# A change to a kernel

A Trainium2 kernel in Tile. Each change is traced through the code before it is run; then its result is given, and at the end why.

## The inputs

The reference program's inputs, by name, type and shape:

~~~text
L0_attn_hidden_states: float32 [2, 1024, 512]
L0_attn_Wq: float32 [512, 1024]
L0_attn_Wk: float32 [512, 1024]
L0_attn_Wv: float32 [512, 2048]
L0_attn_Wg: float32 [512, 2048]
L0_attn_Ws: float32 [512, 1024]
L0_attn_Wo: float32 [2048, 512]
L0_attn_g_norm_weight: float32 [128]
L0_ffn_w_router: float32 [2, 512]
L0_ffn_w_fc: float32 [2, 2048, 512]
L0_ffn_w_proj: float32 [2, 512, 2048]
~~~

## The kernel

This version passes the check below. Parts that the changes do not touch are left out, as marked.

~~~python
from contextlib import ExitStack, nullcontext
import concourse.bass as bass
import concourse.tile as tile
from concourse.ap import dram_disjoint_views
from concourse import mybir
from concourse.bass import ts
from concourse.masks import make_identity
from concourse._compat import with_exitstack
F32 = mybir.dt.float32
AF = mybir.ActivationFunctionType
ALU = mybir.AluOpType
AX = mybir.AxisListType
P = 128
B, T, D = 2, 1024, 512
NT = B * T // P
# ... lines 16 to 20 left out
H, DK, DV, M = 16, 64, 128, 64
HG = 4
NG = H // HG
NPR = HG // 2
NC = T // P
EPS = 1e-5
NSLOT = 17 * P
REGION = NSLOT + P
# ... lines 29 to 51 left out
):
    nc = tc.nc
    PSUM = bass.MemoryType.PSUM
    const = ctx.enter_context(tc.tile_pool(name="const", bufs=1))
    large = ctx.enter_context(tc.tile_pool(name="large", bufs=11))
    sums = ctx.enter_context(tc.tile_pool(name="sums", bufs=6))
    wpool = ctx.enter_context(tc.tile_pool(name="wq", bufs=1))
    work = ctx.enter_context(tc.tile_pool(name="work", bufs=2))
    small = ctx.enter_context(tc.tile_pool(name="small", bufs=3))
    ps2 = ctx.enter_context(tc.tile_pool(name="ps2", bufs=2, space=PSUM))
    ps1 = ctx.enter_context(tc.tile_pool(name="ps1", bufs=1, space=PSUM))
    def token_rows(ph):
        return [large_tile([P, 4, ROW], f"x{ph}_{blk}") for blk in range(NBLK)]
    def large_tile(shape, name):
        return large.tile(shape, F32, tag="big", name=name)
    def sum_tile(shape, name):
        return sums.tile(shape, F32, tag="sum", name=name)
    rows = token_rows(0)
    wrow = wpool.tile([P, P, DC, NE], F32, tag="wq", name="wrow")
    for i in range(NT):
        (nc.scalar if i in (1, 3) else nc.sync).dma_start(
            out=rows[i // 4][:, i % 4, 0:D], in_=x_in[i]
        )
        if i == 1:
            nc.sync.dma_start(
                out=wrow.rearrange("p q c e -> p (q c e)"),
                in_=w_router.rearrange("q f -> (q f)").unsqueeze(0).to_broadcast([P, P * DC * NE]),
            )
    ident = const.tile([P, P], F32, tag="ident", name="ident")
# ... lines 81 to 103 stand in the diff
        wrow[:, :, :, 1].rearrange("p q c -> p c q"), ALU.subtract,
    )
    wd = wd.rearrange("p c q -> p (c q)")
    toki = const.tile([P, NT], mybir.dt.int32, tag="toki", name="toki")
    nc.gpsimd.iota(toki, pattern=[[P, NT]], base=0, channel_multiplier=1)
    tokid = const.tile([P, NT], F32, tag="tokid", name="tokid")
    nc.gpsimd.tensor_copy(tokid, toki)
    tili = const.tile([P, NT], mybir.dt.int32, tag="tili", name="tili")
    nc.gpsimd.iota(tili, pattern=[[P, NT]], base=0, channel_multiplier=0)
    tile0 = const.tile([P, NT], F32, tag="tile0", name="tile0")
    nc.gpsimd.tensor_copy(tile0, tili)
    def number_tokens(rows, blk, to):
        nc.gpsimd.tensor_copy(
            rows[blk][:, :, ROW - 1 : ROW].bitcast(mybir.dt.int32),
            toki[:, ts(to, 4)].unsqueeze(2),
        )
    for blk in range(NBLK):
        number_tokens(rows, blk, x1_block(blk))
    gn = const.tile([P, 1], F32, tag="gn", name="gn")
    nc.sync.dma_start(out=gn, in_=g_norm)
    gnh = const.tile([P, 1], F32, tag="gnh", name="gnh")
    nc.vector.tensor_scalar(gnh, gn, 0.5, None, ALU.mult)
    sk_st = const.tile([P, NPR, 2 * M], F32, tag="sk", name="sk")
    sv_st = const.tile([P, NPR, 2 * DV], F32, tag="sv", name="sv")
    nc.gpsimd.memset(sk_st, 0.0)
    nc.gpsimd.memset(sv_st, 0.0)
    sloti = work.tile([P, 2 * P], mybir.dt.int32, tag="e", name="sloti")
    nc.gpsimd.iota(sloti, pattern=[[1, 2 * P]], base=0, channel_multiplier=0)
    slot = work.tile([P, 2 * P], F32, tag="uT", name="slot")
    nc.gpsimd.tensor_copy(slot, sloti)
    xs = tc.dram_tile([NE * REGION, ROW], F32, name="xs")
    xs_views = dram_disjoint_views(xs, NT + NE)
    x1 = tc.dram_tile([NT * P, D], F32, name="x1")
# ... lines 137 to 142 stand in the diff
        nc.sync.dma_start(out=t, in_=src)
        return t
    def layernorm_T(src, rows, xT, b, ph):
        for blk in range(2 * b, 2 * b + 2):
            xT[blk] = large_tile([P, DC, 512], f"xnT{ph}_{blk}")
            for j in range(4):
                nm = f"{ph}_{blk}_{j}"
                xn = work.tile([P, D], F32, tag="xr", name=f"xr{nm}")
                if b == 0:
                    x = rows[blk][:, j, 0:D]
                else:
                    x = xn
                    nc.sync.dma_start(out=x, in_=src[ts(x1_block(blk) * 4 + j, P), :])
                st = small.tile([P, 6], F32, tag="bnst", name=f"bnst{nm}")
                nc.vector.bn_stats(st, x)
                mv = small.tile([P, 2], F32, tag="mv", name=f"mv{nm}")
                nc.vector.bn_aggr(mv, st)
                rstd = small.tile([P, 1], F32, tag="rstd", name=f"rstd{nm}")
# ... lines 161 to 166 stand in the diff
                nc.scalar.copy(xT[blk][:, :, ts(j, P)], tp)
                yield
    A_TAGS = ("kET", "v", "sg", "msk")
    OP_TAGS = ((ps2, "at"), (ps2, "at"), (ps1, "ok"), (ps1, "ov"))
    def small_t(shape, tag, name, dt=F32, bufs=2):
        return small.tile(shape, dt, tag=tag, name=name, bufs=bufs)
    def load_expert(src, e, ck, name):
        t = large_tile([P, src.shape[2]], name)
        nc.sync.dma_start(
            out=t, in_=src[bass.ds(e * NHQ + ck, 1), :, :].rearrange("o p f -> p (o f)")
        )
        return t
    class Mixture:
        def __init__(self, ph, plan, split):
            self.ph, self.rows, self.split = ph, None, split
            self.passes, self.groups = plan
            self.starts = [sum(self.passes[:j]) for j in range(NPASS)]
            self.e1 = small_t([P, NT], "e1", f"e1{ph}")
            self.run = small_t([P, NT], "run", f"run{ph}")
            self.before = small_t([P, NT], "bef", f"bef{ph}")
# ... lines 187 to 192 stand in the diff
            row = self.rows[i // 4][:, i % 4, :]
            st = small.tile([P, 6], F32, tag="bnst", name=f"bnst{nm}")
            V.bn_stats(st, row[:, 0:D])
            V.bn_aggr(row[:, D : D + 2], st)
            prod = work.tile([P, D], F32, tag="xr" if self.split else "sq", name=f"pr{nm}")
            V.scalar_tensor_tensor(
                prod, row[:, 0:D], row[:, D : D + 1], wd, ALU.subtract, ALU.mult,
# ... lines 200 to 206 stand in the diff
            V, ph, e1, run, before = nc.vector, self.ph, self.e1, self.run, self.before
            i0 = self.ranked
            g = slice(i0, i0 + n)
            rows = self.rows[i0 // 4][:, i0 % 4 : i0 % 4 + n, :]
            nm = f"{ph}_{i0}"
            V.tensor_scalar(e1[:, g].unsqueeze(2), rows[:, :, D + 2 : D + 3], 0.0, None, ALU.is_lt)
            V.tensor_tensor_scan(
                run[:, g], ones[:, 0:n], e1[:, g],
                run[:, i0 - 1 : i0] if i0 else 0.0, ALU.mult, ALU.add,
# ... lines 216 to 227 stand in the diff
            nc.scalar.activation(rstd, rstd, AF.Sqrt, bias=eps)
            V.reciprocal(rstd, rstd)
            for i in range(i0, i0 + n):
                nc.gpsimd.indirect_dma_start(
                    out=xs_views[i][:, :],
                    out_offset=bass.IndirectOffsetOnAxis(ap=self.pos[:, i : i + 1], axis=0),
                    in_=rows[:, i - i0, :],
                    in_offset=None,
                )
            self.ranked += n
        def count(self, name, *ns):
            total = ps1.tile([P, len(ns)], F32, tag="tr", name=f"{name}p{self.ph}")
            for i, n in enumerate(ns):
                nc.tensor.matmul(
                    total[:, i : i + 1], lhsT=ones, rhs=self.run[:, n - 1 : n],
# ... lines 243 to 245 left out
        def lead_pass(self):
            V, ph, own = nc.vector, self.ph, self.own
            half = self.passes[0] * P
            total = self.count("nl", self.ranked)
            tab = small_t([P, 2], "ltab", f"ltab{ph}", mybir.dt.int32)
            self.base = small_t([P, 1], "base", f"base{ph}")
            V.tensor_scalar(tab[:, 0:1], total, float(half), None, ALU.is_ge)
            V.tensor_scalar(self.base, total, float(half), float(REGION), ALU.is_ge, ALU.mult)
            V.tensor_copy(tab[:, 1:2], self.base)
# ... lines 255 to 258 left out
            load = lambda: load_expert(w_fc, self.ex[0], 0, f"wfc{ph}_0_0")
# ... lines 260 to 268 left out
        def pick(self):
# ... lines 270 to 273 left out
            for i in range(n):
                last = V.tensor_scalar(one[:, i, :], slot, rel[:, i : i + 1], None, ALU.is_equal)
            xT = large_tile([P, DC, s], "xsT_0")
            for half in range(2):
                pp = ps2.tile([P, 2, s], F32, tag="at", name=f"pick{half}")
# ... lines 279 to 368 left out
    def ffn(m, views):
# ... lines 370 to 399 left out
        def activate(h, hc, nm, psum=False):
# ... lines 401 to 403 left out
                r = work.tile([P, n], F32, tag="th", name=f"r{nm}")
# ... lines 405 to 408 left out
            at = work.tile([P, n], F32, tag=A_TAGS[hc], name=f"a{nm}", bufs=3)
# ... lines 410 to 415 left out
                hp = ps2.tile([P, n], F32, tag="pj", name=f"hp{nm}")
# ... lines 417 to 425 left out
        def token_sums(ps, xT):
            lo, hi = slice(0, 256), slice(256, 512)
            T = sum_tile([P, 3, 2, 256], f"T{ph}_{ps}")
# ... lines 429 to 438 left out
        def weight_sums(ps, ck, wfc):
# ... lines 440 to 442 left out
            a21 = w[:, 0, :, hi]
            G = nc.gpsimd
# ... lines 445 to 451 left out
        def output_sums(ps, ck, wp):
# ... lines 453 to 456 left out
            G = nc.gpsimd
# ... lines 458 to 464 left out
        def unit_sums(ps, ck, q, a):
# ... lines 466 to 477 left out
            V.tensor_tensor(S[1], S[0], a[q][:, lo], ALU.subtract)
            V.tensor_tensor(S[2], a[q][:, lo], a[q][:, hi], ALU.subtract)
            V.tensor_tensor(S[3], a[q + 2][:, lo], S[1], ALU.subtract)
            return S
        def flush():
            while late:
                late.pop(0)()
        def hidden_fast(ps, ck, xT, T, wfc, S, a, sums):
# ... lines 486 to 488 left out
            for q in range(2):
                nm = f"{ph}_{ps}_{ck}_{q}"
                first, second = ts(q, P), slice(256 + q * P, 256 + (q + 1) * P)
                U = ps2.tile([P, 256], F32, tag="pj", name=f"hU{nm}")
                V = ps2.tile([P, 256], F32, tag="pj", name=f"hV{nm}")
                C = ps1.tile([P, 256], F32, tag="st", name=f"hC{nm}")
                def product(bank, left, right, start):
                    for d in range(2):
                        m.mark = nc.tensor.matmul(
                            bank, lhsT=left[:, d, :], rhs=right[:, d, :],
                            start=start and d == 0, stop=d == 1, skip_group_check=True,
                        )
                def keep(name):
# ... lines 502 to 509 stand in the diff
                product(C, w[:, 1, :, first], xT[:, 2:4, lo], True)
                added = nc.vector.tensor_tensor(hA[:, lo], C, p1, ALU.add)
                with tc.issue_after(added.ins):
                    flush()
                yield
                product(U, S[1][:, :, first], T[1], False)
                u2 = keep("e")
                yield
                product(U, S[2][:, :, first], T[2], False)
                u3 = keep("uT")
                nc.vector.tensor_tensor(hB[:, hi], V, u3, ALU.add)
                yield
                product(U, w[:, 1, :, second], T[3], False)
                nc.scalar.copy(hB[:, lo], U)
                a[q + 2] = activate(hB, q + 2, nm + "b")
                yield
                product(V, S[3][:, :, first], xT[:, 2:4, hi], False)
                nc.vector.tensor_tensor(hA[:, hi], V, u2, ALU.add)
                a[q] = activate(hA, q, nm + "a")
                late.append(lambda q=q: sums.append(unit_sums(ps, ck, q, a)))
        def send(ps, j, raw):
            tok = raw[:, j, ROW - 1 : ROW].bitcast(mybir.dt.int32)
            to, most = views[m.starts[ps] + j], NT * P - 1
            if m.split and ps == NPASS - 1:
                to, most = to[0:T, :], T - 1
            nc.gpsimd.indirect_dma_start(
                out=to,
# ... lines 537 to 542 left out
        def project_fast(ps, ck, a, S, wp, R, p, raw):
# ... lines 544 to 549 left out
                p["sum"] = large_tile([P, 4, 2, 256], f"osum_{nm}")
            acc = p["sum"]
            def product(bank, left, right, first, last):
                for t in range(2):
                    for q in range(2):
                        nc.tensor.matmul(
                            bank[:, t, :], lhsT=left(q)[:, ts(t, P)], rhs=right(q),
                            start=first and q == 0 and (t == 0 or last),
                            stop=last and q == 1, skip_group_check=True,
                        )
                        yield
            def keep(i, left, right):
                yield from product(p[i], left, right, ck == 0, ck == NHQ - 1)
            def add(i, left, right):
                bank = ps2.tile([P, 2, 256], F32, tag="at", name=f"oa{i}_{nm}")
                yield from product(bank, left, right, True, True)
                if ck == 0:
                    nc.scalar.copy(acc[:, i], bank)
                else:
                    nc.vector.tensor_tensor(acc[:, i], bank, acc[:, i], ALU.add)
# ... lines 570 to 578 left out
            u3 = work.tile([P, 2, 256], F32, tag="th", name=f"ou3{ph}_{ps}")
# ... lines 580 to 597 left out
        def project(ps, ck, a, wp, ops, raw):
            for j in range(PASSES[ps]):
                if ck == 0:
                    pool, tag = OP_TAGS[j]
                    ops.append(pool.tile([P, D], F32, tag=tag, name=f"op{ph}_{ps}_{j}"))
                for hc in range(HQ // P):
                    nc.tensor.matmul(
                        ops[j], lhsT=a[hc][:, ts(j, P)], rhs=wp[:, ts(hc, D)],
                        start=(ck == 0 and hc == 0), stop=(ck == NHQ - 1 and hc == HQ // P - 1),
                    )
                    yield
                if ck == NHQ - 1:
                    y = raw[:, j, 0:D]
                    nc.vector.scalar_tensor_tensor(
                        y, ops[j], weight[ps][:, j : j + 1], y, ALU.mult, ALU.add
                    )
                    send(ps, j, raw)
# ... lines 615 to 693 left out
        for _ in pending:
# ... lines 695 to 700 left out
    class Attention:
        def __init__(self, ph):
            self.ph, self.rows, self.xT = ph, [None] * NBLK, [None] * NBLK
            self.vg, self.ks, self.q, self.o = {}, {}, {}, {}
            self.pe = None
        def norm(self, b):
            return layernorm_T(x1, self.rows, self.xT, b, self.ph)
        def load_rows(self, blk):
            self.rows[blk] = large_tile([P, 4, ROW], f"x{self.ph}_{blk}")
            for j in range(4):
                nc.sync.dma_start(
                    out=self.rows[blk][:, j, 0:D], in_=x1[ts(x1_block(blk) * 4 + j, P), :]
                )
            number_tokens(self.rows, blk, blk)
        def weight_sums(self):
            G = nc.gpsimd
            def sums(b11, b12, b21, b22, T):
                G.tensor_tensor(T[:, 0], b12, b11, ALU.subtract)
                yield
                G.tensor_tensor(T[:, 1], b22, T[:, 0], ALU.subtract)
                yield
                G.tensor_tensor(b12, b22, b12, ALU.subtract)
                yield
                G.tensor_tensor(T[:, 2], b21, T[:, 1], ALU.subtract)
                yield
            def store(to, T, t3):
                nc.sync.dma_start(out=to[:, 0:2], in_=T[:, 0:2])
# ... lines 728 to 736 stand in the diff
                        out=w[:, 2 * i : 2 * i + 2, :],
                        in_=src[g].rearrange("p (k d n) -> p k d n", k=2, d=2)[:, :, d, :],
# ... lines 739 to 746 stand in the diff
                    parts = w[:, 0], w[:, 2], w[:, 1], w[:, 3]
                    to = vg_sums[g].rearrange("p (t d n) -> p t d n", t=4, d=2)[:, :, d, :]
                    T = sum_tile([P, 3, 512], f"G{g}_{d}")
# ... lines 750 to 762 stand in the diff
            nm = f"{b}_{g}"
            sums = vg_sums[g].rearrange("p (h t d n) -> p h t d n", h=2, t=2, d=2)
            T = []
            wv = load_w(w_v[g], f"wv{nm}").rearrange("p (k d n) -> p k d n", k=2, d=2)
            for h in range(2):
                T.append(large_tile([P, 2, 2, 512], f"vgT{h}_{nm}"))
                nc.sync.dma_start(out=T[h], in_=sums[:, h])
                if h == 0:
                    b22 = sum_tile([P, 2, 512], f"wg{nm}")
                    nc.sync.dma_start(
# ... lines 773 to 793 stand in the diff
        def on_pe(op, *args, **kw):
            with tc.issue_after(att.pe.ins) if att.pe else nullcontext():
                att.pe = op(*args, **kw)
        def product(bank, left, right, start):
            for d in range(2):
                on_pe(
                    nc.tensor.matmul,
                    bank, lhsT=left[:, d], rhs=right[:, d],
                    start=start and d == 0, stop=d == 1, skip_group_check=True,
                )
        def halves(u):
            x = xT[u.blk]
            t0, t1 = (ts(v.c % 4, P) for v in (u, units[u.n + 1]))
            return x[:, 0:2, t0], x[:, 2:4, t0], x[:, 0:2, t1], x[:, 2:4, t1]
        def token_sums(u):
            a11, a12, a21, a22 = halves(u)
            u.S = S = sum_tile([P, 4, 2, P], f"X{u.nm}")
            V = nc.vector
            V.tensor_tensor(S[:, 0], a21, a22, ALU.add)
            V.tensor_tensor(S[:, 1], S[:, 0], a11, ALU.subtract)
            V.tensor_tensor(S[:, 2], a11, a21, ALU.subtract)
            V.tensor_tensor(S[:, 3], a12, S[:, 1], ALU.subtract)
        def values_gates(u):
            pair = u, units[u.n + 1]
            B11, B21, B22, T1, T2, T3, T4 = att.vg[u.b, u.g]
            a11, a12, a21, a22 = halves(u)
            U = ps1.tile([P, 512], F32, tag="ok", name=f"U{u.nm}")
            def keep(bank, tag, name):
                t = work.tile([P, 512], F32, tag=tag, name=f"{name}{u.nm}")
                nc.scalar.copy(t, bank)
                return t
            def out(tag, v):
                return work.tile([P, 512], F32, tag=tag, name=f"{tag}{v.nm}", bufs=3)
            def gate(v, bank, other):
                v.sg = out("sg", v)
                nc.vector.tensor_tensor(v.sg, bank, other, ALU.add)
                th = work.tile([P, HG * DV], F32, tag="th", name=f"th{v.nm}")
                nc.scalar.activation(th, v.sg, AF.Tanh, scale=0.5)
                nc.vector.scalar_tensor_tensor(v.sg, th, 1.0, v.sg, ALU.add, ALU.mult)
            product(U, a11, B11, True)
            p1 = keep(U, "th", "p1")
            token_sums(u)
            yield
            C = ps2.tile([P, 512], F32, tag="pj", name=f"C{u.nm}")
            product(C, a12, B21, True)
            u.v = out("v", u)
            nc.vector.tensor_tensor(u.v, C, p1, ALU.add)
            yield
            V = ps2.tile([P, 512], F32, tag="pj", name=f"V{u.nm}")
            product(V, u.S[:, 0], T1, True)
            p5 = keep(V, "th", "p5")
            product(U, u.S[:, 1], T2, False)
            u2 = keep(U, "xr", "u2")
            yield
            product(V, u.S[:, 3], B22, False)
            gate(u, V, u2)
            yield
            product(U, u.S[:, 2], T3, False)
            gate(pair[1], U, p5)
            yield
            product(U, a22, T4, False)
            pair[1].v = out("v", pair[1])
# ... lines 856 to 898 stand in the diff
                return
            u.qT = work.tile([P, NPR, 512], F32, tag="qT", name=f"qT{u.nm}")
            for pr in range(NPR):
                pj = ps2.tile([P, 512], F32, tag="pj", name=f"pq{u.nm}_{pr}")
                for dc in range(DC):
                    c0 = dc * HG * DK + pr * P
                    on_pe(
                    nc.tensor.matmul,
                        pj, lhsT=att.q[u.b, u.g][:, c0 : c0 + P], rhs=xT[u.blk][:, dc, :],
                        start=(dc == 0), stop=(dc == DC - 1),
                    )
                nc.scalar.mul(u.qT[:, pr, :], pj, DK ** -0.5)
        def transpose_keys_slots(u):
            tp = ps1.tile([P, 2 * NPR, P], F32, tag="tr", name=f"tk{u.nm}")
            for pr in range(NPR):
                on_pe(nc.tensor.transpose, tp[:, pr, :], u.k[:, ts(pr, P)], ident)
                on_pe(nc.tensor.transpose, tp[:, NPR + pr, :], u.E[:, ts(pr, P)], ident)
            u.kET = work.tile([P, 2 * NPR, P], F32, tag="kET", name=f"kET{u.nm}", bufs=3)
            nc.scalar.copy(u.kET, tp)
        def masked_products(u, name, lT, rT):
            m = work.tile([P, HG, P], F32, tag="msk", name=f"{name}{u.nm}", bufs=3)
            for j in range(2):
                r = slice(j * 64, (j + 1) * 64)
                pp = ps2.tile([P, NPR, P], F32, tag="at", name=f"{name}p{u.nm}_{j}")
                for pr in range(NPR):
                    on_pe(
                    nc.tensor.matmul,
# ... lines 926 to 932 stand in the diff
                u, "A", u.kET[:, 0:NPR, :], u.qT[:, :, ts(u.c % 4, P)]
            )
        def running_sum(u, prev):
            u.CT = work.tile([P, NPR, P], F32, tag="CT", name=f"CT{u.nm}")
            for pr in range(NPR):
                nc.vector.tensor_tensor_scan(
                    u.CT[:, pr, :], ones, u.kET[:, NPR + pr, :],
                    prev.CT[:, pr, P - 1 : P] if u.c else 0.0, ALU.mult, ALU.add,
                )
            u.rC = work.tile([P, NPR, P], F32, tag="rC", name=f"rC{u.nm}")
            nc.vector.reciprocal(u.rC, u.CT)
        def slot_scores(u):
            op = ps2.tile([P, NPR, P], F32, tag="at", name=f"ok{u.nm}")
            for pr in range(NPR if u.c else 0):
                on_pe(
                    nc.tensor.matmul, op[:, pr, :], lhsT=sk_st[:, pr, :],
                    rhs=u.qT[:, pr, ts(u.c % 4, P)], start=(pr == 0), stop=False,
                    skip_group_check=True,
                )
            for pr in range(NPR):
                for j in range(2):
                    on_pe(
                        nc.tensor.matmul, op[j * M : (j + 1) * M, pr, :],
                        lhsT=u.E[:, ts(2 * pr + j, M)], rhs=u.A[:, j * NPR + pr, :],
                        start=(u.c == 0), stop=True, skip_group_check=True,
                    )
            u.sT = work.tile([P, NPR, P], F32, tag="sT", name=f"sT{u.nm}", bufs=1)
# ... lines 960 to 1001 left out
        def outputs(u):
            op = ps1.tile([P, HG, DV], F32, tag="ov", name=f"ov{u.nm}")
# ... lines 1004 to 1023 left out
            sg = u.sg.rearrange("p (h v) -> p h v", h=HG)
            u.gated = then.gated = nc.gpsimd.tensor_tensor(sg, sg, ms.to_broadcast([P, HG, DV]), ALU.mult)
            u.og = work.tile([P, HG, DV], F32, tag="og", name=f"og{u.nm}")
            nc.vector.tensor_tensor(u.og, op, sg, ALU.mult)
        def value_state_products(u):
            if u.c == NC - 1:
                return
            u.svp = ps1.tile([P, NPR, DV], F32, tag="st", name=f"svp{u.nm}")
            for h in range(HG):
                j = h % 2
                on_pe(
                    nc.tensor.matmul, u.svp[j * M : (j + 1) * M, h // 2, :],
                    lhsT=u.E[:, ts(h, M)], rhs=u.v[:, ts(h, DV)], start=True, stop=True,
                )
        def update_value_state(u):
            if u.c == NC - 1:
                return
            for j in range(2):
                r, v = slice(j * M, (j + 1) * M), ts(j, DV)
                st = sv_st[r, :, v]
                if u.c == 0:
                    nc.vector.tensor_copy(st, u.svp[r, :, :])
                else:
                    nc.vector.tensor_tensor(st, u.svp[r, :, :], st, ALU.add)
        def transpose_out(u):
            tp = ps1.tile([P, HG, P], F32, tag="tr", name=f"to{u.nm}")
            for h in range(HG):
# ... lines 1051 to 1069 stand in the diff
                for c in range(NC):
                    u = Unit()
                    u.g, u.b, u.c = g, b, c
                    u.i = b * NC + c
                    u.blk = u.i // 4
                    u.nm = f"_{g}_{u.i}"
                    u.n = len(units)
# ... lines 1077 to 1083 stand in the diff
                ahead = values_gates(units[i + 1])
            if ahead is not None:
# ... lines 1086 to 1143 stand in the diff
                        att.load_queries(v.b, v.g)
                    elif cur.c == 5:
# ... lines 1146 to 1159 stand in the diff
    first_mixture.rows = rows
    for i in range(FIRST[1][0]):
        first_mixture.feed()
    first_mixture.lead_pass()
    norm = att.norm(0)
    weight_steps, done = att.weight_sums(), 0
    for ps, ck in ffn(first_mixture, x1_views):
        if ps == NPASS - 1 and ck >= 2 and att.rows[ck - 2] is None:
            att.load_rows(ck - 2)
# ... lines 1169 to 1179 stand in the diff
        pass
    last_steps = ffn(last_mixture, out_views)
    attention(att, last_mixture, last_steps, weight_steps)
    for _ in last_steps:
        pass
def kernel(**inputs):
    import numpy as np
    import concourse.bacc as bacc
    from concourse.bass_utils import run_bass_kernel_spmd
    a = {k.removeprefix("L0_"): np.asarray(v) for k, v in inputs.items()}
# ... lines 1190 to 1192 left out
    proj = a["ffn_w_proj"].reshape(NE, D, NHQ, HQ // P, P).transpose(0, 2, 4, 3, 1)
    ks = np.concatenate(
        [columns(a["attn_Wk"], HG * DK), columns(a["attn_Ws"], HG * M)], axis=3
    )
    laid = {
        "x": a["attn_hidden_states"].reshape(NT, P, D),
        "w_fc": fc.reshape(NE * NHQ, P, DC * HQ),
        "w_proj": proj.reshape(NE * NHQ, P, HQ // P * D),
        "w_router": a["ffn_w_router"].reshape(NE, DC, P).transpose(2, 1, 0).reshape(P, DC * NE),
        "w_q": columns(a["attn_Wq"], HG * DK).reshape(NG, P, -1),
        "w_ks": ks.reshape(NG, P, -1),
        "w_v": columns(a["attn_Wv"], HG * DV).reshape(NG, P, -1),
        "w_g": columns(a["attn_Wg"], HG * DV).reshape(NG, P, -1),
        "w_o": a["attn_Wo"].reshape(NG, HG, DV, D).transpose(0, 2, 1, 3).reshape(NG, P, -1),
# ... lines 1207 to 1216 left out
    args.append(nc.dram_tensor("out_0_dram", (NT, P, D), F32, kind="ExternalOutput").ap())
# ... lines 1218 to 1221 left out
~~~

## The check

Each version is built for the chip and then run in the instruction-level simulator with its race detector on. The run must end, and the outputs must be finite and agree with the reference within bounds. A version can fail by a data race, a semaphore race, a deadlock, NaN or inf, wrong values, a read of memory that it has not written, or a refusal by the build. The simulator fills memory that was never written with NaN and refuses most reads of bytes that still belong to an earlier tile. Tile gives a tile its slot at its first write; tiles of one tag take their slots in the order in which the code first writes them, while other ready work may be reordered; a deadlock over slots is found when the kernel is built.

## Change 1, to the kernel above

~~~diff
--- before.py
+++ after.py
@@ -81,23 +81,20 @@
     make_identity(nc, ident)
     ones = const.tile([P, P], F32, tag="ones", name="ones")
     nc.gpsimd.memset(ones, 1.0)
-    causal = const.tile([P, NPR, P], F32, tag="causal", name="causal")
-    for h in range(NPR):
-        nc.gpsimd.affine_select(
-            out=causal[:, h, :],
-            in_=ones,
-            pattern=[[1, P]],
-            compare_op=ALU.is_ge,
-            fill=0.0,
-            base=0,
-            channel_multiplier=-1,
-        )
+    causal = const.tile([P, 1, P], F32, tag="causal", name="causal")
+    nc.gpsimd.affine_select(
+        out=causal[:, 0, :],
+        in_=ones,
+        pattern=[[1, P]],
+        compare_op=ALU.is_ge,
+        fill=0.0,
+        base=0,
+        channel_multiplier=-1,
+    )
     eps = const.tile([P, 1], F32, tag="eps", name="eps")
     nc.gpsimd.memset(eps, EPS)
     warm = const.tile([P, 1], F32, tag="warm", name="warm")
     nc.scalar.activation(warm, eps, AF.Sqrt)
-    strict = const.tile([P, P], F32, tag="strict", name="strict")
-    nc.gpsimd.tensor_tensor(strict, causal[:, 0, :], ident, ALU.subtract)
     wd = const.tile([P, DC, P], F32, tag="wd", name="wd")
     nc.vector.tensor_tensor(
         wd, wrow[:, :, :, 0].rearrange("p q c -> p c q"),
@@ -137,6 +134,7 @@
     x1_views = dram_disjoint_views(x1, NSLOT // P)
     out_views = dram_disjoint_views(out.rearrange("n p d -> (n p) d"), NSLOT // P)
     vg_sums = [tc.dram_tile([P, 2 * 4 * 512], F32, name=f"vgs{g}") for g in range(NG)]
+    o_sums = [tc.dram_tile([P, 2 * 4 * 256], F32, name=f"os{g}") for g in range(NG)]
     ks_sums = [tc.dram_tile([P, 2 * 4 * 256], F32, name=f"kss{g}") for g in range(NG)]
     def load_w(src, name):
         t = large_tile([P, src.shape[1]], name)
@@ -161,6 +159,7 @@
                 nc.scalar.activation(rstd, mv[:, 1:2], AF.Sqrt, bias=eps)
                 nc.vector.reciprocal(rstd, rstd)
                 nc.vector.tensor_scalar(xn, x, mv[:, 0:1], rstd, ALU.subtract, ALU.mult)
+                yield
                 tp = ps1.tile([P, DC, P], F32, tag="tr", name=f"ln{nm}")
                 for dc in range(DC):
                     nc.tensor.transpose(tp[:, dc, :], xn[:, ts(dc, P)], ident)
@@ -187,6 +186,7 @@
             self.pos = small_t([P, NT], "pos", f"pos{ph}", mybir.dt.int32)
             self.own = small_t([P, NPASS], "own", f"own{ph}")
             self.seen = self.ranked = self.done = 0
+            self.deferred = not split
         def feed(self):
             V, i = nc.vector, self.seen
             nm = f"{self.ph}_{i}"
@@ -200,7 +200,10 @@
                 accum_out=row[:, D + 2 : D + 3],
             )
             self.seen += 1
-            if self.seen == self.ranked + self.groups[self.done]:
+            if not self.deferred:
+                self.settle()
+        def settle(self):
+            while self.done < len(self.groups) and self.seen >= self.ranked + self.groups[self.done]:
                 self.rank(self.groups[self.done])
                 self.done += 1
         def rank(self, n):
@@ -216,12 +219,13 @@
             )
             V.tensor_tensor(before[:, g], run[:, g], e1[:, g], ALU.subtract)
             rp = ps1.tile([P, NT], F32, tag="st", name=f"rp{nm}")
-            nc.tensor.matmul(rp[:, 0:n], lhsT=strict, rhs=e1[:, g], start=True, stop=False)
+            nc.tensor.matmul(rp[:, 0:n], lhsT=causal[:, 0, :], rhs=e1[:, g], start=True, stop=False)
             nc.tensor.matmul(rp[:, 0:n], lhsT=ones, rhs=before[:, g], start=False, stop=True)
             r0 = self.r0 = small_t([P, n], "r0", f"r0{nm}")
             r1 = self.r1 = small_t([P, n], "r1", f"r1{nm}")
-            V.tensor_tensor(r0, tokid[:, g], rp[:, 0:n], ALU.subtract)
-            V.scalar_tensor_tensor(r1, rp[:, 0:n], float(REGION), r0, ALU.add, ALU.subtract)
+            V.tensor_tensor(r0, tokid[:, g], e1[:, g], ALU.add)
+            V.tensor_tensor(r0, r0, rp[:, 0:n], ALU.subtract)
+            V.scalar_tensor_tensor(r1, rp[:, 0:n], float(REGION - 1), r0, ALU.add, ALU.subtract)
             V.tensor_tensor(r1, r1, e1[:, g], ALU.mult)
             V.tensor_tensor(self.pos[:, g], r0, r1, ALU.add)
             rstd = rows[:, :, D + 1 : D + 2]
@@ -502,8 +506,8 @@
                     t = work.tile([P, 256], F32, tag=name, name=f"{name}{nm}")
                     nc.scalar.copy(t, U)
                     return t
-                hA = work.tile([P, 512], F32, tag="oT", name=f"hA{nm}")
-                hB = work.tile([P, 512], F32, tag="oT", name=f"hB{nm}")
+                hA = work.tile([P, 512], F32, tag="xr", name=f"hA{nm}")
+                hB = work.tile([P, 512], F32, tag="th", name=f"hB{nm}")
                 product(U, w[:, 0, :, first], xT[:, 0:2, lo], True)
                 p1 = keep("rC")
                 product(V, S[0][:, :, first], T[0], True)
@@ -728,9 +732,9 @@
                 nc.sync.dma_start(out=to[:, 2], in_=t3)
                 nc.sync.dma_start(out=to[:, 3], in_=T[:, 2])
             def load(j):
-                g, d = j // 3, j % 3
-                if d == 2:
-                    return load_w(w_ks[g], f"kw{g}")
+                g, d = j // 4, j % 4
+                if d >= 2:
+                    return load_w((w_ks, w_o)[d - 2][g], f"kw{g}_{d}")
                 w = large_tile([P, 4, 512], f"gw{g}_{d}")
                 for i, src in enumerate((w_v, w_g)):
                     nc.sync.dma_start(
@@ -739,8 +743,8 @@
                     )
                 return w
             w = None
-            for j in range(3 * NG):
-                g, d = j // 3, j % 3
+            for j in range(4 * NG):
+                g, d = j // 4, j % 4
                 if w is None:
                     w = load(j)
                 if d < 2:
@@ -750,13 +754,13 @@
                 else:
                     w = w.rearrange("p (k d n c) -> p k d n c", k=2, d=2, n=2)
                     parts = w[:, 0, :, 0], w[:, 0, :, 1], w[:, 1, :, 0], w[:, 1, :, 1]
-                    to = ks_sums[g].rearrange("p (t d c) -> p t d c", t=4, d=2)
-                    T = sum_tile([P, 3, 2, 256], f"K{g}")
+                    to = (ks_sums, o_sums)[d - 2][g].rearrange("p (t d c) -> p t d c", t=4, d=2)
+                    T = sum_tile([P, 3, 2, 256], f"K{g}_{d}")
                 for i, _ in enumerate(sums(*parts, T)):
                     if i == 3:
                         store(to, T, parts[1])
                     if i == 1:
-                        ahead = load(j + 1) if j != 2 and j + 1 < 3 * NG else None
+                        ahead = load(j + 1) if j != 3 and j + 1 < 4 * NG else None
                     yield
                 w = ahead
         def load_values_gates(self, b, g):
@@ -773,21 +777,22 @@
                         out=b22, in_=w_g[g].rearrange("p (k d n) -> p k d n", k=2, d=2)[:, 1]
                     )
             self.vg[b, g] = wv[:, 0], wv[:, 1], b22, T[0][:, 0], T[0][:, 1], T[1][:, 0], T[1][:, 1]
-        def load_keys_slots(self, b, g):
-            nm = f"{b}_{g}"
-            w = w_ks[g].rearrange("p (k d n c) -> p k d n c", k=2, d=2, n=2)
-            B = sum_tile([P, 3, 2, 256], f"wks{nm}")
+        def load_halves(self, src, sums, name):
+            w = src.rearrange("p (k d n c) -> p k d n c", k=2, d=2, n=2)
+            B = sum_tile([P, 3, 2, 256], f"w{name}")
             for k in range(2):
                 nc.sync.dma_start(out=B[:, k], in_=w[:, k, :, 0])
-            T = large_tile([P, 4, 2, 256], f"ksT{nm}")
-            nc.sync.dma_start(out=T, in_=ks_sums[g].rearrange("p (t d c) -> p t d c", t=4, d=2))
+            T = large_tile([P, 4, 2, 256], f"T{name}")
+            nc.sync.dma_start(out=T, in_=sums.rearrange("p (t d c) -> p t d c", t=4, d=2))
             nc.sync.dma_start(out=B[:, 2], in_=w[:, 1, :, 1])
-            self.ks[b, g] = B[:, 0], B[:, 1], B[:, 2], T[:, 0], T[:, 1], T[:, 2], T[:, 3]
+            return B[:, 0], B[:, 1], B[:, 2], T[:, 0], T[:, 1], T[:, 2], T[:, 3]
+        def load_keys_slots(self, b, g):
+            self.ks[b, g] = self.load_halves(w_ks[g], ks_sums[g], f"ks{b}_{g}")
         def load_queries(self, b, g):
             self.q[b, g] = wpool.tile([P, DC * HG * DK], F32, tag="wq", name=f"wq{b}_{g}")
             nc.sync.dma_start(out=self.q[b, g], in_=w_q[g])
         def load_outputs(self, b, g):
-            self.o[b, g] = load_w(w_o[g], f"wo{b}_{g}")
+            self.o[b, g] = self.load_halves(w_o[g], o_sums[g], f"o{b}_{g}")
     def attention(att, then, then_steps, weight_steps):
         rows, xT = att.rows, att.xT
         then.rows = rows
@@ -856,43 +861,88 @@
             nc.scalar.copy(pair[1].v, U)
             yield
         def keys_slots(u):
-            pair = u, units[u.n + 1]
+            w = units[u.n + 1]
             B11, B21, B22, T1, T2, T3, T4 = att.ks[u.b, u.g]
             a11, a12, a21, a22 = halves(u)
             bank = ps2.tile([P, 2, 256], F32, tag="pj", name=f"kU{u.nm}")
             U, V = bank[:, 0], bank[:, 1]
-            def keep(bank, tag):
-                t = work.tile([P, 256], F32, tag=tag, name=f"{tag}{u.nm}", bufs=1)
-                nc.scalar.copy(t, bank)
-                return t
             def key(v):
                 v.k = work.tile([P, HG * DK], F32, tag="k", name=f"k{v.nm}")
                 return v.k
-            def slot(v, bank, other):
+            def slot(v):
                 v.E = work.tile([P, HG * M], F32, tag="E", name=f"E{v.nm}", bufs=3)
-                nc.vector.tensor_tensor(v.E, bank, other, ALU.add)
+                return v.E
+            def exp(v, bank):
+                nc.vector.tensor_tensor(v.E, bank, v.E, ALU.add)
                 nc.vector.tensor_scalar(v.E, v.E, -32.0, 32.0, ALU.max, ALU.min)
                 nc.scalar.activation(v.E, v.E, AF.Exp)
+            product(V, a12, B21, True)
+            nc.scalar.copy(key(u), V)
+            yield
             product(U, a11, B11, True)
-            p1 = keep(U, "kp")
-            C = ps2.tile([P, 256], F32, tag="pj", name=f"kC{u.nm}")
-            product(C, a12, B21, True)
-            nc.vector.tensor_tensor(key(u), C, p1, ALU.add)
+            nc.vector.tensor_tensor(u.k, U, u.k, ALU.add)
+            yield
+            product(U, u.S[:, 1], T2, False)
+            nc.scalar.copy(slot(u), U)
             yield
             product(V, u.S[:, 0], T1, False)
-            p5 = keep(V, "kv")
-            product(U, u.S[:, 1], T2, False)
-            u2 = keep(U, "ku")
+            nc.scalar.copy(slot(w), V)
             yield
             product(V, u.S[:, 3], B22, False)
-            slot(u, V, u2)
+            exp(u, V)
             yield
             product(U, u.S[:, 2], T3, False)
-            slot(pair[1], U, p5)
+            exp(w, U)
             yield
             product(U, a22, T4, False)
-            nc.scalar.copy(key(pair[1]), U)
-            yield
+            nc.scalar.copy(key(w), U)
+            yield
+        def project_out(u):
+            w = units[u.n + 1]
+            B11, B21, B22, T1, T2, T3, T4 = att.o[u.b, u.g]
+            V, nm = nc.vector, f"o{u.nm}"
+            last = u.n >= n - 4
+            bank = (ps1 if last else ps2).tile([P, 2, 256], F32, tag="ok" if last else "pj", name=f"po{nm}")
+            def add(i, v, k):
+                x = rows[v.blk][:, v.c % 4, ts(k, 256)]
+                V.tensor_tensor(x, bank[:, i], x, ALU.add)
+            a11, a12 = u.oT[:, 0:2], u.oT[:, 2:4]
+            product(bank[:, 1], a12, B21, True)
+            add(1, u, 0)
+            yield
+            product(bank[:, 0], a11, B11, True)
+            add(0, u, 0)
+            yield
+            a21, a22 = w.oT[:, 0:2], w.oT[:, 2:4]
+            product(bank[:, 0], w.S[:, 1], T2, False)
+            add(0, u, 1)
+            yield
+            product(bank[:, 1], w.S[:, 0], T1, False)
+            add(1, w, 1)
+            yield
+            product(bank[:, 1], w.S[:, 3], B22, False)
+            add(1, u, 1)
+            feed(u)
+            yield
+            product(bank[:, 0], w.S[:, 2], T3, False)
+            add(0, w, 1)
+            yield
+            product(bank[:, 0], a22, T4, False)
+            add(0, w, 0)
+            feed(w)
+            yield
+        def out_sums(u, w):
+            a11, a12 = u.oT[:, 0:2], u.oT[:, 2:4]
+            a21, a22 = w.oT[:, 0:2], w.oT[:, 2:4]
+            w.S = S = work.tile([P, 4, 2, P], F32, tag="so", name=f"so{w.nm}", bufs=1)
+            V = nc.vector
+            V.tensor_tensor(S[:, 0], a21, a22, ALU.add)
+            V.tensor_tensor(S[:, 1], S[:, 0], a11, ALU.subtract)
+            V.tensor_tensor(S[:, 3], a12, S[:, 1], ALU.subtract)
+            V.tensor_tensor(S[:, 2], a11, a21, ALU.subtract)
+        def feed(u):
+            if u.g == NG - 1:
+                then.feed()
         def queries(u, prev):
             if u.c % 4:
                 u.qT = prev.qT
@@ -926,7 +976,7 @@
                         pp[:, pr, :], lhsT=lT[r, pr, :], rhs=rT[r, pr, :],
                         start=True, stop=True,
                     )
-                nc.vector.tensor_tensor(m[:, ts(j, NPR), :], pp, causal[:, 0:NPR, :], ALU.mult)
+                nc.vector.tensor_tensor(m[:, ts(j, NPR), :], pp, causal.to_broadcast([P, NPR, P]), ALU.mult)
             return m
         def scores(u):
             u.A = masked_products(
@@ -1051,19 +1101,6 @@
                 on_pe(nc.tensor.transpose, tp[:, h, :], u.og[:, h, :], ident)
             u.oT = work.tile([P, HG, P], F32, tag="oT", name=f"oT{u.nm}")
             nc.scalar.activation(u.oT, tp, AF.Copy, scale=gnh)
-        def project_out(u):
-            tag = "at" if u.i >= NT - 3 and u.g == NG - 1 else "pj"
-            pj = ps2.tile([P, D], F32, tag=tag, name=f"po{u.nm}")
-            for h in range(HG):
-                on_pe(
-                    nc.tensor.matmul,
-                    pj, lhsT=u.oT[:, h, :], rhs=att.o[u.b, u.g][:, ts(h, D)],
-                    start=(h == 0), stop=(h == HG - 1),
-                )
-            x = rows[u.blk][:, u.c % 4, 0:D]
-            nc.vector.tensor_tensor(x, pj, x, ALU.add)
-            if u.g == NG - 1:
-                then.feed()
         units = []
         for b in range(B):
             for g in range(NG):
@@ -1077,7 +1114,7 @@
                     units.append(u)
         n = len(units)
         norm = att.norm(1)
-        ahead = keys = None
+        ahead = keys = outs = None
         def project_ahead(i):
             nonlocal ahead
             if ahead is None and i % 2 and i + 1 < n:
@@ -1086,58 +1123,76 @@
                 next(ahead)
         for _ in range(4):
             project_ahead(-1)
-        for i in range(n + 2):
+        for i in range(n + 3):
             cur = units[i] if i < n else None
             mid = units[i - 1] if 1 <= i <= n else None
-            old = units[i - 2] if i >= 2 else None
-            def project(even, odd):
-                if i >= n - 1:
+            old = units[i - 2] if 2 <= i < n + 2 else None
+            def project(even, odd, last=0):
+                for _ in range(last if i >= n - 1 else 0):
                     next(then_steps)
-                for step in (odd if i % 2 else even) if cur else "":
-                    if step == "v":
+                for step in odd if i % 2 else even:
+                    if step == "o":
+                        if outs:
+                            next(outs)
+                    elif not cur:
+                        pass
+                    elif step == "v":
                         project_ahead(i)
                     else:
                         next(keys)
             if cur and i % 2 == 0:
                 keys = keys_slots(cur)
-            project("k", "v")
+            project("kok", "vo", 1)
             if mid:
                 slot_scores(mid)
-            project("k", "v")
+            project("kok", "v")
+            if i == n + 2:
+                break
             if old:
                 transpose_out(old)
+                if i % 2:
+                    out_sums(units[i - 3], old)
             if mid:
                 slot_softmax(mid)
-            project("kvk", "v")
+            project("kvk", "v", 1)
             if mid:
                 transpose_u(mid)
                 update_key_state(mid)
-            project("k", "v")
+            project("vk", "ov", 1)
+            with tc.issue_after(att.pe.ins):
+                then.settle()
             if mid:
                 slot_weights(mid)
                 value_state_products(mid)
-            project("v", "")
+            if cur:
+                transpose_keys_slots(cur)
+                running_sum(cur, mid)
+                queries(cur, mid)
+            project("", "o")
             if cur and i % 2 == 0:
                 ahead = None
             if mid:
                 outputs(mid)
                 update_value_state(mid)
-                if mid.b == 0 and mid.c < 6 and mid.g < NG - 1:
+                if mid.b == 0 and mid.g < NG - 1:
                     with tc.issue_after(mid.gated.ins):
                         next(weight_steps)
                         next(weight_steps)
             if cur:
-                transpose_keys_slots(cur)
-                running_sum(cur, mid)
-                queries(cur, mid)
-            if old:
-                project_out(old)
+                scores(cur)
+            if old and i % 2 == 0:
+                outs = project_out(old)
+            project("o", "o")
             if cur:
-                scores(cur)
-                if cur.g == NG - 1 and cur.b == 0:
+                if (cur.b, cur.g) == (0, NG - 1) and cur.c or (cur.b, cur.g, cur.c) == (1, 0, 0):
+                    with tc.issue_after(att.pe.ins):
+                        next(norm)
+                if (cur.b, cur.g) == (0, NG - 1):
                     next(norm)
                 if cur.g == 0 and cur.b and cur.c in (1, 2):
                     att.load_rows(2 * cur.b + cur.c - 1)
+                if cur.c == 1 and (cur.b, cur.g) not in att.o:
+                    att.load_outputs(cur.b, cur.g)
                 if cur.c >= 4 and cur.n + NC < n:
                     v = units[cur.n + NC]
                     if cur.c == 4:
@@ -1146,14 +1201,13 @@
                         att.load_values_gates(v.b, v.g)
                     elif cur.c == 6:
                         att.load_keys_slots(v.b, v.g)
-                    else:
-                        att.load_outputs(v.b, v.g)
                 if cur.g == NG - 1 and cur.b == B - 1:
                     if cur.c == 1:
                         then.lead_pass()
                     elif cur.c >= 3:
                         with tc.issue_after(mid.gated.ins):
                             next(then_steps)
+        then.settle()
     first_mixture = Mixture(0, FIRST, True)
     last_mixture = Mixture(2, LAST, False)
     att = Attention(1)
@@ -1169,11 +1223,12 @@
         if ps == NPASS - 1 and ck == 3:
             with tc.issue_after(first_mixture.mark_dve.ins):
                 next(norm, None)
+                next(norm, None)
             if (0, 0) not in att.vg:
                 for load in (att.load_values_gates, att.load_keys_slots, att.load_queries, att.load_outputs):
                     load(0, 0)
         if ps == 2 and ck == 2:
-            for _ in range(min(3, 12 - done)):
+            for _ in range(min(4, 16 - done)):
                 next(weight_steps)
                 done += 1
     for _ in norm:
~~~

### Trace

1. Hunks in order.
- `causal` shrinks to [P,1,P]; `strict` is removed.
- `o_sums` adds DRAM tiles of 2048 columns.
- `layernorm_T` gains a yield between `xn` and its transposes.
- `Mixture` gains `deferred` and `settle`; `rank` uses inclusive `causal`.
- `hA`/`hB` move from tag "oT" to "xr"/"th".
- `weight_sums` has four jobs per group, the fourth being `w_o`.
- `load_halves` serves keys and outputs, with one "sum" and one "big" tile each.
- `keys_slots` has seven steps in one "pj" bank; kp/kv/ku disappear.
- `project_out` is a seven-step generator on unit pairs; `out_sums` adds tag "so".
- The mask is broadcast; the main loop runs to n+3 with new step strings; `load_outputs` moves to c==1; the first mixture takes 16 weight steps.

2. Rank arithmetic. `causal[k,m]` is 1 for m>=k, so `lhsT=causal` gives exclusive count + e1. `r0 = tokid + e1 - rp` is tokid minus the exclusive count, as before. For e1=1, r1 = excl+1+REGION-1-r0, again the old value. For e1=0 the product is zero. Both dependencies run through named tiles. No printed line still reads `strict`; left-out lines cannot be read.

3. Space. Causal -512 B, strict -512 B, kp/kv/ku -3072 B, "so" [4,2,128] F32 +4096 B: net zero. The tags "xr" and "th" already hold 2048 B tiles. Space closes.

4. Are the key steps counted right? Even trips give "kok" 2, "kok" 2, "kvk" 2, "vk" 1: seven, against seven yields. Values take four "v" on an odd trip and two on the next even trip, against six yields. The prologue's four plus two at i=0 match. `token_sums` runs on step 1 of the odd trip, so `u.S` exists before keys step 3.

5. Do written bits survive the new order? `product(V, a12, B21, True)` fills V, which is copied to u.k. `product(U, a11, B11, True)` clears the whole bank's bits and sets only U's columns. U then accumulates S1·T2 and goes to u.E. `product(V, u.S[:, 0], T1, False)` finds clear bits and overwrites, as the PSUM page of the Trainium skill states. V then adds S3·B22, so `exp(u, V)` gives u2+p5+p4. U adds S2·T3 and meets p5 in w.E, then adds a22·T4 for w.k. These are the old sums. The copies to u.k and u.E read one half of a bank whose other half is written next; Tile serializes same-bank accesses inside the tile.

6. Tag "k" has two slots. u.k replaces units[i-2].k, last used in trip i-1. w.k is written in "vk", after `update_key_state(mid)` in code order, so its slot can be released without needing w.k.

7. Output steps. Even end 1; odd "vo" 1, "ov" 1, "o" 1, end 1; next even "kok" twice: 1+4+2 = 7, against seven yields. For units 0 and 1, step 1 runs at i=2 after `transpose_out(0)`, and step 2 at the start of i=3 needs only u.oT. Then `transpose_out(1)` and `out_sums(units[0], old)` precede step 3, which reads w.S. Steps 6 and 7 run at i=4, before `transpose_out(2)` takes an oT slot. "so" is free before i=5.

8. End of loop. For units 62 and 63, step 1 is at i=64, steps 2 to 5 at i=65, and 6 and 7 at i=66 before the break. At i=66 `old` is None and unused before the break. At i=65, `units[i - 3]` is 62. The final `then.settle()` covers the last feed.

9. Output values. u's first half gets both starting products. Its second half gets U after T2 and V=p5+p4. w's second half gets p5 and U after T3; its first half gets U after T4. `feed(u)` follows u's fourth add and `feed(w)` follows w's last, so feed order stays 0..15. The view (k d n c)=2·2·2·256 fits HG·D=2048 and matches the oT halves.

10. Weight steps. Total 16 jobs × 4 = 64 yields: 16 in the first mixture if its block is met four times (12 by threes before, 16 by fours now), then 24 units × 2 = 48. Are sums stored before they are loaded? In group g, by c=5 ten steps are done, so both value/gate sums are stored. By c=6 twelve are done, the twelfth storing key sums. The output store is step 16, at next c=0; `load_outputs` runs at c=1.

11. Norm. (0,3,c=0) takes one step, c=1..7 two each and (1,0,0) one: 16 for eight rows. Block 2 is ready by c=4, before `project_ahead(31)`; block 3 finishes at i=32 and is first needed around i=35. One `xn` stays live across trips beside one `u2`: two "xr" slots. In `ffn` the two paired `next(norm, None)` leave no `xn` held.

12. "sum" slots at c=1: X, wg, wks, old outputs, new outputs, T = 6 of 6. Old outputs end at c=2, before X and T are allocated again at c=3. "big" at c=1, b=0: rows 2, xT 2, values 3, keys 1, old outputs 1, w and ahead 2, new outputs 1 = 12 against 11. Does this close a cycle? The new output tile waits for old outputs, whose steps 5 to 7 need no new big tile. Job w also releases on its own. So it is a delay. At (1,0,2), unit 31 is fed at i=34 and `settle` follows before rows 3 load.

13. "pj" has two slots. The output bank spans trips. Keys take the second on an even trip; C and V take it in turn on an odd one. `queries` runs after keys finish and before the next output bank. Near the end, ffn's U and V could fill both. Output pair 58 finishes at i=62; pairs 60 and 62 use "ok", which values' U leaves at i=62. Only three `then_steps` precede keys(62), as before. If hidden work began by the third, pair 58 behind keys(62) on PE could cycle. The `ffn` driver lines are left out, so this stays unclosed but unproved. Ffn's sum tiles beside the extra output tile are likewise unseen.

14. If `activate` makes an `r` here, hB "th" beside `r` "th" gives two live; hA "xr" is one. Attention's values have ended once i=62 is past. The short "ou3" lifetime is in left-out lines.

15. `causal.to_broadcast([P, NPR, P])` reads a stride-zero middle dimension in SBUF on VectorE, legal as an access pattern; each half covers NPR=2 heads. `att.pe` is set by the prologue before `issue_after(att.pe.ins)`.

16. Weighing: arithmetic, step counts, first reads and space all agree. The riskiest new access is `product(bank[:, 1], w.S[:, 0], T1, False)`, closed by the preceding `product(bank[:, 0], a11, B11, True)`. The remaining risk is a slot cycle among ffn, "pj"/"ok" and "sum" at the tail. The forecast is a pass, with deadlock as the main alternative.

Verdict before the run: it passes the check (chance of passing: 75 in 100).

### Result

The version passed the check. It also gave the right result on a Trainium2 chip.

## Why change 1 passed

A near version deadlocked:

~~~text
DeadlockException: Deadlock detected!
Tile hU2_0_1_0_13341 (needed by I-13346, InstMatmult from kernel.py::501) is waiting for a slot of tag 'pj' of pool 'ps2' (bufs=2); all of that tag's slots are held by hU2_0_0_1_13198, hV2_0_0_1_13199.
Tile hB2_0_0_1_13202 (needed by I-13283, InstTensorTensor from kernel.py::524) is waiting for a slot of tag 'oT' of pool 'work' (bufs=2); all of that tag's slots are held by hA2_0_0_1_13201, oT_3_14_13178.
Tile oa1_2_0_0_13412 (needed by I-13413, InstMatmult from kernel.py::559) is waiting for a slot of tag 'at' of pool 'ps2' (bufs=2); all of that tag's slots are held by o0_2_0_0_13360, oa0_2_0_0_13364.
[cut]
~~~

From that version to this one:

~~~diff
--- before.py
+++ after.py
@@ -204,5 +204,5 @@
                 self.settle()
         def settle(self):
-            if self.done < len(self.groups) and self.seen >= self.ranked + self.groups[self.done]:
+            while self.done < len(self.groups) and self.seen >= self.ranked + self.groups[self.done]:
                 self.rank(self.groups[self.done])
                 self.done += 1
@@ -507,6 +507,6 @@
                     nc.scalar.copy(t, U)
                     return t
-                hA = work.tile([P, 512], F32, tag="oT", name=f"hA{nm}")
-                hB = work.tile([P, 512], F32, tag="oT", name=f"hB{nm}")
+                hA = work.tile([P, 512], F32, tag="xr", name=f"hA{nm}")
+                hB = work.tile([P, 512], F32, tag="th", name=f"hB{nm}")
                 product(U, w[:, 0, :, first], xT[:, 0:2, lo], True)
                 p1 = keep("rC")
~~~

The place most easily broken is the tail, where hidden-layer steps of the last mixture run between the last attention units. `project_out` now works on a pair. `out_sums` reads `u.oT[:, 2:4]` and `u.oT[:, 0:2]` together with `w.oT`, so oT_3_14 stays held until the oT of unit 63 exists. Here `hA` uses tag "xr" and `hB` tag "th", which leaves both "oT" slots to the pair.

In the near version both were tagged "oT". Its message names hB2_0_0_1 waiting, with hA2_0_0_1 and oT_3_14 holding the slots. By the code, hA is released only by `activate(hA, q, nm + "a")`, which comes after hB's use. oT_3_14 needs unit 63's transpose, whose "oT" tile is likely first written after hB. Neither slot can free. The wait of hU2_0_1_0 for "pj" follows: hV2_0_0_1 is read by the stalled add into hB. The "at" wait is likely downstream too.

The kernel before the change had the same "oT" tags. There each unit's `project_out` read only its own `u.oT` and ran in the trip of its `transpose_out`, so no oT tile waited for a later one.

The deciding rule, slots in order of first write within a tag, is a stated rule of the check; the cycle comes from message and code.

The trace in hindsight. The forecast was right, but no step closed the decisive risk. Step 14 looked only at the new homes ("`hB` "th" beside `r` "th" gives two live") and never asked what staying in "oT" would do. Step 7 checked "oT" for pair 0 only, and step 8 walked i=64 to 66 without its slots.

The seven key steps, seven output steps, 64 weight steps, 16 norm steps, 12 against 11 "big" tiles and the zero net space all recount.

Steps 10, 13 and 14 rested partly on left-out `ffn` lines, and step 6 on the left-out `update_key_state`. The result settles step 13's open "pj" cycle and the unseen "sum" doubt: this version has neither deadlock.

To carry over. When a change makes a tile wait for its partner from a later trip, list every other user of that tag whose first write falls between the two, above all in the tail where another phase is interleaved, and check that a slot can free without the partner.
